# A change to a kernel

A Trainium2 kernel in Tile for eight cores. Each change is traced through the code before it is run; then its result is given, and at the end why.

## The inputs

From the reference program:

~~~python
kernel_name = 'mk_adj_resnorm_d1_adj_r2_5f6a17'
_drawn_inputs = setup_float32
def setup_float32(seed: int=0):
    np.random.seed(seed)
    _w = jnp.asarray
    def _rec_inputs():
        import jax
        import jax.numpy as jnp
        _gk = jax.random.key(0)
        x = -9.806e-05 + 1 * jax.random.normal(jax.random.fold_in(_gk, 1), (2048, 128), jnp.float32)
        _a = jax.random.bernoulli(jax.random.fold_in(_gk, 2), 0.00195312, (2048, 2048))
        _a = jnp.logical_or(_a, jnp.swapaxes(_a, -1, -2))
        _a = jnp.logical_or(_a, jnp.eye(2048, dtype=bool))
        _af = _a.astype(jnp.float32)
        _af = _af * jax.random.uniform(jax.random.fold_in(_gk, 3), (2048, 2048), jnp.float32, 0.05, 1)
        adj = _af
        return (x, adj)
    x, adj = _rec_inputs()
    def _L0_gnn_setup():
        import jax, jax.numpy as jnp
        import numpy as np
        N_NODE = 2048
        N_FEA_IN = 128
        N_FEA_OUT = 128
        key = jax.random.key(0)
        k_x, k_a, k_w, k_att = jax.random.split(key, 4)
        stdv_w = 1.0 / np.sqrt(N_FEA_OUT)
        stdv_a = 1.0 / np.sqrt(2 * N_FEA_OUT)
        X = jax.random.normal(k_x, (N_NODE, N_FEA_IN), dtype=jnp.float32)
        A = jax.random.uniform(k_a, (N_NODE, N_NODE), dtype=jnp.float32)
        W = jax.random.uniform(k_w, (N_FEA_IN, N_FEA_OUT), minval=-stdv_w, maxval=stdv_w, dtype=jnp.float32)
        a = jax.random.uniform(k_att, (1, 2 * N_FEA_OUT), minval=-stdv_a, maxval=stdv_a, dtype=jnp.float32)
        return {'X': X, 'A': A, 'W': W, 'a': a}
    _L0_gnn_all = _L0_gnn_setup()
    _L0_gnn_in = {k: v for k, v in _L0_gnn_all.items() if k in ('W', 'a')}
    del _L0_gnn_all
    return {'x': x, 'adj': adj, 'L0_gnn_W': _L0_gnn_in['W'], 'L0_gnn_a': _L0_gnn_in['a']}
def setup_float32(seed=0):
    import zlib
    import numpy as np
    out = dict(_drawn_inputs(seed))
    spreads = {}
    factors = {}
    for name, (base, spread) in spreads.items():
        noise = np.random.default_rng([zlib.crc32(name.encode()), seed]).standard_normal(out[name].shape)
        drawn = base * np.exp(spread * noise) if base else spread * noise
        out[name] = jnp.asarray(drawn.astype(out[name].dtype))
    for name, factor in factors.items():
        out[name] = (out[name] * factor).astype(out[name].dtype)
    return out
def setup_inputs():
    return {k: jnp.asarray(v).astype(jnp.bfloat16) for k, v in setup_float32(0).items()}
~~~

## The kernel

This version passes the check below.

~~~python
import concourse.bass as bass
from concourse import mybir
from concourse.masks import make_identity
F32 = mybir.dt.float32
BF16 = mybir.dt.bfloat16
ALU = mybir.AluOpType
ACT = mybir.ActivationFunctionType
N, F, P, C = 2048, 128, 128, 8
NT = N // P
R = N // C
GROUP = [list(range(8))]
def input_shard_spec():
    return {"adj": (("core_a", "core_b", "hbm"), None)}
def kernel(tc, ins, outs):
    nc = tc.nc
    x, adj, w, a = ins["x"], ins["adj"], ins["L0_gnn_W"], ins["L0_gnn_a"]
    out = outs[0]
    pid = nc.sync.partition_id()
    with (
        tc.sbuf_pool(name="const", bufs=1) as cp,
        tc.sbuf_pool(name="work", bufs=3) as wp,
        tc.sbuf_pool(name="att", bufs=6) as ap,
        tc.psum_pool(name="pb", bufs=6) as pb,
        tc.psum_pool(name="pT", bufs=1) as pT,
        tc.psum_pool(name="pH", bufs=1) as pH,
    ):
        nc.scalar.preload_act_table_set("natural_log_exp_and_others")
        ident = cp.tile([P, P], BF16, name="ident")
        make_identity(nc, ident[:])
        ones = cp.tile([P, P], BF16, name="ones")
        nc.gpsimd.memset(ones[:], 1.0)
        tiny = cp.tile([P, 1], F32, name="tiny")
        nc.gpsimd.memset(tiny[:], 1.2e-38)
        eps = cp.tile([P, 1], F32, name="eps")
        nc.gpsimd.memset(eps[:], 1e-5)
        w_sb = cp.tile([P, F], BF16, name="w_sb")
        a_sb = cp.tile([P, 2 * F], BF16, name="a_sb")
        x_sb = cp.tile([P, NT, F], BF16, name="x_sb")
        a_rows = [cp.tile([P, N], BF16, name=f"a_rows{h}") for h in range(2)]
        xo = cp.tile([P, 2, F], BF16, name="xo")
        xv = x[:, :].rearrange("(r p h) f -> p r (h f)", p=P, h=2)
        xs = x_sb[:].rearrange("p (r h) f -> p r (h f)", h=2)
        av = adj[:, :].rearrange("(p h) k -> p h k", h=2)
        nc.sync.dma_start(out=xs[:, 0:4, :], in_=xv[:, 0:4, :])
        nc.scalar.dma_start(out=a_sb[:], in_=a[0:1, :].broadcast_to([P, 2 * F]))
        nc.sync.dma_start(out=w_sb[:], in_=w[:, :])
        nc.scalar.dma_start(out=xs[:, 4:8, :], in_=xv[:, 4:8, :])
        nc.sync.dma_start(out=a_rows[0][:, 0:1024], in_=av[:, 0, 0:1024])
        nc.sync.dma_start(out=a_rows[0][:, 1024:2048], in_=av[:, 0, 1024:2048])
        nc.sync.dma_start(out=a_rows[1][:], in_=av[:, 1, :])
        nc.sync.dma_start(out=xo[:], in_=x[bass.ds(pid * R, R), :].rearrange("(p h) f -> p h f", h=2))
        warm = cp.tile([P, 512], BF16, name="warm")
        nc.vector.memset(warm[:], 1.0)
        wa = cp.tile([P, 2], F32, name="wa")
        scr = cp.tile([P, 2, F], F32, name="scr")
        wac_b = cp.tile([P, P], BF16, name="wac_b")
        war_b = cp.tile([P, P], BF16, name="war_b")
        wab = cp.tile([P, 2], BF16, name="wab")
        xT = cp.tile([P, NT, P], BF16, name="xT")
        vb = cp.tile([P, N], BF16, name="vb")
        r1 = cp.tile([P, NT], F32, name="r1")
        wk = cp.tile([P, NT], F32, name="wk")
        vj = cp.tile([P, NT], F32, name="vj")
        s_ps = pT.tile([P, NT, 2], F32, name="T")
        def heat(n):
            dummy = pb.tile([P, 512], F32, name="bank")
            for _ in range(n):
                nc.tensor.matmul(dummy[:], lhsT=warm[:, 0:P], rhs=warm[:], start=True, stop=True)
        def x_flip(q):
            tp = pb.tile([P, 4, P], BF16, name="bank")
            for t in range(4):
                nc.tensor.transpose(tp[:, t, :], x_sb[:, 4 * q + t, :], ident[:])
            return tp
        def x_take(q, tp):
            dst = xT[:, 4 * q:4 * q + 4, :]
            nc.vector.tensor_copy(dst, tp[:])
        def wa_half(i):
            sl = slice(F, 2 * F) if i == 0 else slice(0, F)
            nc.vector.scalar_tensor_tensor(
                out=scr[:, i, :], in0=w_sb[:], scalar=1.0, in1=a_sb[:, sl],
                op0=ALU.mult, op1=ALU.mult, accum_out=wa[:, i:i + 1])
        def s_mm(q):
            for t in range(4 * q, 4 * q + 4):
                nc.tensor.matmul(s_ps[:, t, :], lhsT=xT[:, t, :], rhs=wab[:], start=True, stop=True)
        def v_mm(q):
            vps = pb.tile([P, 512], F32, name="bank")
            nc.tensor.matmul(vps[:], lhsT=wac_b[:], rhs=xT[:, 4 * q:4 * q + 4, :].rearrange("p t f -> p (t f)"), start=True, stop=True)
            nc.scalar.activation(vb[:, 512 * q:512 * q + 512], vps[:], ACT.Exp, scale=0.99)
        def r_exp(sl):
            nc.scalar.activation(r1[:, sl], s_ps[:, sl, 0], ACT.Exp)
            nc.scalar.activation(wk[:, sl], s_ps[:, sl, 0], ACT.Exp, scale=0.01)
        aT = cp.tile([P, 2, NT, P], BF16, name="aT")
        def a_col(h, t):
            r, hh = divmod(t, 2)
            return a_rows[h][:, R * r + hh:R * r + hh + 2 * P - 1:2]
        def load_aT(h, q, eng):
            tp = pb.tile([P, 4, P], BF16, name="bank")
            for t in range(4):
                nc.tensor.transpose(tp[:, t, :], a_col(h, 4 * q + t), ident[:])
            if eng == 0:
                nc.vector.tensor_copy(aT[:, h, 4 * q:4 * q + 4, :], tp[:])
            elif eng == 2:
                nc.vector.tensor_copy(aT[:, h, 4 * q:4 * q + 4, :], tp[:])
            else:
                nc.scalar.copy(aT[:, h, 4 * q:4 * q + 4, :], tp[:])
        g = cp.tile([P, NT, N], BF16, name="g")
        def g_first(q):
            sl = slice(512 * q, 512 * q + 512)
            nc.vector.tensor_scalar(g[:, 0, sl], vb[:, sl], r1[:, 0:1], wk[:, 0:1], op0=ALU.mult, op1=ALU.max)
        xw = cp.tile([P, NT, F], BF16, name="xw")
        def load_xw(q):
            xp = pb.tile([P, 4, F], F32, name="bank")
            for t in range(4):
                nc.tensor.matmul(xp[:, t, :], lhsT=xT[:, 4 * q + t, :], rhs=w_sb[:], start=True, stop=True)
            nc.scalar.copy(xw[:, 4 * q:4 * q + 4, :], xp[:])
        order = tc.manual_schedule(engines={mybir.EngineType.PE})
        order.__enter__()
        with tc.manual_schedule(engines={mybir.EngineType.DVE, mybir.EngineType.Activation}):
            heat(4)
            t0, t1 = x_flip(0), x_flip(1)
            wa_half(1)
            nc.scalar.activation(wac_b[:], ones[:], ACT.Copy, scale=wa[:, 1:2])
            x_take(0, t0)
            x_take(1, t1)
            wa_half(0)
            nc.vector.tensor_copy(wab[:], wa[:])
            v_mm(0)
            v_mm(1)
            t2, t3 = x_flip(2), x_flip(3)
            x_take(2, t2)
            x_take(3, t3)
            s_mm(0)
            r_exp(slice(0, 4))
            load_aT(0, 0, 1)
            g_first(0)
            v_mm(2)
            v_mm(3)
            g_first(1)
            s_mm(1)
            s_mm(2)
            s_mm(3)
            r_exp(slice(4, 16))
            g_first(2)
            g_first(3)
            nc.scalar.activation(vj[:], s_ps[:, :, 1], ACT.Exp, scale=0.99)
            nc.vector.tensor_scalar(war_b[:], ones[:], wa[:, 0:1], None, op0=ALU.mult)
        def own_rows():
            tp = pb.tile([P, 2, P], BF16, name="bank")
            for h in range(2):
                nc.tensor.transpose(tp[:, h, :], xo[:, h, :], ident[:])
            nc.scalar.copy(xoT[:], tp[:])
        def own_exps():
            so = pb.tile([P, 2 + R], F32, name="bank")
            for h in range(2):
                nc.tensor.matmul(so[:, h:h + 1], lhsT=xoT[:, h, :], rhs=wab[:, 0:1], start=True, stop=True)
            nc.tensor.matmul(so[:, 2:2 + R], lhsT=war_b[:], rhs=xoT[:].rearrange("p h f -> p (h f)"), start=True, stop=True)
            nc.scalar.activation(wi[:], so[:, 0:2], ACT.Exp, scale=0.01)
            nc.scalar.activation(ub[:].rearrange("p h f -> p (h f)"), so[:, 2:2 + R], ACT.Exp, scale=0.99)
        xoT = cp.tile([P, 2, P], BF16, name="xoT")
        wi = cp.tile([P, 2], F32, name="wi")
        ub = cp.tile([P, 2, P], BF16, name="ub")
        extra = {(0, 11): lambda: load_aT(0, 1, 1), (1, 0): lambda: load_aT(0, 2, 1), (2, 0): lambda: load_aT(0, 3, 1),
                 (3, 0): own_rows, (4, 0): own_exps}
        for q in range(4):
            extra[(5 + 2 * q, 0)] = lambda q=q: load_aT(1, q, 1)
            extra[(6 + 2 * q, 0)] = lambda q=q: load_xw(q)
        nps0 = [pb.tile([P, 4, P], F32, name="bank") for _ in range(4)]
        for k in range(NT):
            if k > 0:
                nc.vector.tensor_scalar(g[:, k, :], vb[:], r1[:, k:k + 1], wk[:, k:k + 1], op0=ALU.mult, op1=ALU.max)
            for j in range(NT):
                nc.tensor.matmul(nps0[j // 4][:, j % 4, :], lhsT=g[:, k, j * P:(j + 1) * P], rhs=aT[:, 0, k, :],
                                 start=(k == 0 and j % 4 == 0), stop=(k == NT - 1), skip_group_check=True)
                if (k, j) in extra:
                    extra[(k, j)]()
        gt = [cp.tile([P, NT, P], BF16, name=f"gt{h}") for h in range(2)]
        for h in range(2):
            for j in range(NT):
                nc.gpsimd.tensor_scalar(gt[h][:, j, :], ub[:, h, :], vj[:, j:j + 1], 1.0, op0=ALU.mult, op1=ALU.max)
        T_ps = [None, None]
        tm = [None, None]
        def att(h, j0, n, nps):
            sq = wp.tile([P, 4, P], F32, name="sq")[:, 0:n, :]
            nc.scalar.activation(sq, nps, ACT.Square)
            nc.scalar.activation(sq, sq, ACT.Ln, bias=tiny[:])
            e = wp.tile([P, 4, P], BF16, name="e")[:, 0:n, :]
            nc.scalar.activation(e, sq, ACT.Exp, scale=-1.0)
            gn = wp.tile([P, 4, P], BF16, name="gn")[:, 0:n, :]
            nc.vector.tensor_tensor(gn, nps, gt[h][:, j0:j0 + n, :], op=ALU.mult)
            at = ap.tile([P, 4, P], BF16, name="at")
            nc.vector.tensor_tensor(at[:, 0:n, :], gn, e, op=ALU.mult)
            return at
        def add_T(h, j0, n, at):
            for jj in range(n):
                j = j0 + jj
                nc.tensor.matmul(T_ps[h][:], lhsT=at[:, jj, :], rhs=xw[:, j, :], start=(j == 0), stop=(j == NT - 1))
        def num1(j0, n):
            nps = pb.tile([P, 4, P], F32, name="bank")
            for jj in range(n):
                j = j0 + jj
                for k in range(NT):
                    nc.tensor.matmul(nps[:, jj, :], lhsT=g[:, k, j * P:(j + 1) * P], rhs=aT[:, 1, k, :],
                                     start=(k == 0), stop=(k == NT - 1))
            return att(1, j0, n, nps[:, 0:n, :])
        tall = [cp.tile([P, C, F], BF16, name=f"tall{h}") for h in range(2)]
        every = cp.tile([P, C, 2 * F], BF16, name="every")
        with tc.collective(replica_groups=GROUP, shared_outs=[tall[0][:], tall[1][:], every[:]], sems=3) as cc:
            def send_T(h):
                tm[h] = cp.tile([P, F], BF16, name=f"tm{h}")
                nc.vector.tensor_scalar(tm[h][:], T_ps[h][:], wi[:, h:h + 1], None, op0=ALU.mult)
                inc = cc.remote_dma_broadcast_einops(tall[h][:], tm[h][:], remote_sem=cc.sems[h], repeat="R p f -> S p R f")
                cc.wait_inc(cc.sems[h], inc, acquire=[tall[h][:]])
            def add_H(h):
                for m in range(2):
                    if h == 0:
                        nc.tensor.matmul(H[m][:], lhsT=ident[:], rhs=xo[:, m, :], start=True, stop=False, skip_group_check=True)
                    for r in range(C):
                        nc.tensor.matmul(H[m][:], lhsT=aT[:, m, 2 * r + h, :], rhs=tall[h][:, r, :],
                                         start=False, stop=(h == 1 and r == C - 1), skip_group_check=True)
            T_ps[0] = pT.tile([P, F], F32, name="T")
            a0 = [att(0, 4 * q, 4, nps0[q][:]) for q in range(4)]
            b0 = num1(0, 4)
            add_T(0, 0, 4, a0[0])
            add_T(0, 4, 4, a0[1])
            b1 = num1(4, 4)
            add_T(0, 8, 4, a0[2])
            add_T(0, 12, 4, a0[3])
            send_T(0)
            b2 = num1(8, 4)
            T_ps[1] = pT.tile([P, F], F32, name="T")
            add_T(1, 0, 4, b0)
            b3 = num1(12, 2)
            add_T(1, 4, 4, b1)
            b4 = num1(14, 1)
            add_T(1, 8, 4, b2)
            b5 = num1(15, 1)
            add_T(1, 12, 2, b3)
            H = [pH.tile([P, F], F32, name="H"), pb.tile([P, F], F32, name="bank")]
            add_H(0)
            add_T(1, 14, 1, b4)
            add_T(1, 15, 1, b5)
            send_T(1)
            heat(7)
            add_H(1)
            order.__exit__(None, None, None)
            st = cp.tile([P, 2, 6], F32, name="st")
            mv = cp.tile([P, 2, 2], F32, name="mv")
            rs = cp.tile([P, 2], F32, name="rs")
            ob = cp.tile([P, 2, F], BF16, name="ob")
            for h in range(2):
                nc.vector.bn_stats(st[:, h, :], H[h][:])
                nc.vector.bn_aggr(mv[:, h, :], st[:, h, :])
                nc.scalar.activation(rs[:, h:h + 1], mv[:, h, 1:2], ACT.Ln, bias=eps[:])
                nc.scalar.activation(rs[:, h:h + 1], rs[:, h:h + 1], ACT.Exp, scale=-0.5)
                nc.vector.tensor_scalar(ob[:, h, :], H[h][:], mv[:, h, 0:1], rs[:, h:h + 1], op0=ALU.subtract, op1=ALU.mult)
            inc = cc.remote_dma_broadcast_einops(every[:], ob[:].rearrange("p h f -> p (h f)"), remote_sem=cc.sems[2], repeat="R p f -> S p R f")
            cc.wait_inc(cc.sems[2], inc, acquire=[every[:]])
        nc.sync.dma_start(out=out[:, :].rearrange("(r p h) f -> p r (h f)", p=P, h=2), in_=every[:])
~~~

## The check

Each version is built for the chip and then run in the instruction-level simulator with its race detector on. The run must end, and the outputs must be finite and agree with the reference within bounds. A version can fail by a data race, a semaphore race, a deadlock, NaN or inf, wrong values, a read of memory that it has not written, or a refusal by the build. The simulator fills memory that was never written with NaN and refuses most reads of bytes that still belong to an earlier tile. Tile gives a tile its slot at its first write; tiles of one tag take their slots in the order in which the code first writes them, while other ready work may be reordered; a deadlock over slots is found when the kernel is built.

## Change 1, to the kernel above

~~~diff
--- before.py
+++ after.py
@@ -1,28 +1,27 @@
-import concourse.bass as bass
 from concourse import mybir
 from concourse.masks import make_identity
 F32 = mybir.dt.float32
 BF16 = mybir.dt.bfloat16
 ALU = mybir.AluOpType
 ACT = mybir.ActivationFunctionType
+ENG = mybir.EngineType
 N, F, P, C = 2048, 128, 128, 8
 NT = N // P
 R = N // C
+PK = 136
 GROUP = [list(range(8))]
 def input_shard_spec():
-    return {"adj": (("core_a", "core_b", "hbm"), None)}
+    return {"adj": (("core_a", "core_b", "hbm"), None), "x": (("core_a", "core_b", "hbm"), None)}
 def kernel(tc, ins, outs):
     nc = tc.nc
     x, adj, w, a = ins["x"], ins["adj"], ins["L0_gnn_W"], ins["L0_gnn_a"]
     out = outs[0]
-    pid = nc.sync.partition_id()
     with (
         tc.sbuf_pool(name="const", bufs=1) as cp,
         tc.sbuf_pool(name="work", bufs=3) as wp,
         tc.sbuf_pool(name="att", bufs=6) as ap,
-        tc.psum_pool(name="pb", bufs=6) as pb,
+        tc.psum_pool(name="pb", bufs=7) as pb,
         tc.psum_pool(name="pT", bufs=1) as pT,
-        tc.psum_pool(name="pH", bufs=1) as pH,
     ):
         nc.scalar.preload_act_table_set("natural_log_exp_and_others")
         ident = cp.tile([P, P], BF16, name="ident")
@@ -33,152 +32,62 @@
         nc.gpsimd.memset(tiny[:], 1.2e-38)
         eps = cp.tile([P, 1], F32, name="eps")
         nc.gpsimd.memset(eps[:], 1e-5)
+        warm = cp.tile([P, 512], BF16, name="warm")
+        nc.vector.memset(warm[:], 1.0)
         w_sb = cp.tile([P, F], BF16, name="w_sb")
         a_sb = cp.tile([P, 2 * F], BF16, name="a_sb")
-        x_sb = cp.tile([P, NT, F], BF16, name="x_sb")
         a_rows = [cp.tile([P, N], BF16, name=f"a_rows{h}") for h in range(2)]
         xo = cp.tile([P, 2, F], BF16, name="xo")
-        xv = x[:, :].rearrange("(r p h) f -> p r (h f)", p=P, h=2)
-        xs = x_sb[:].rearrange("p (r h) f -> p r (h f)", h=2)
         av = adj[:, :].rearrange("(p h) k -> p h k", h=2)
-        nc.sync.dma_start(out=xs[:, 0:4, :], in_=xv[:, 0:4, :])
+        nc.sync.dma_start(out=w_sb[:], in_=w[:, :])
         nc.scalar.dma_start(out=a_sb[:], in_=a[0:1, :].broadcast_to([P, 2 * F]))
-        nc.sync.dma_start(out=w_sb[:], in_=w[:, :])
-        nc.scalar.dma_start(out=xs[:, 4:8, :], in_=xv[:, 4:8, :])
+        nc.sync.dma_start(out=xo[:], in_=x[:, :].rearrange("(p h) f -> p h f", h=2))
         nc.sync.dma_start(out=a_rows[0][:, 0:1024], in_=av[:, 0, 0:1024])
         nc.sync.dma_start(out=a_rows[0][:, 1024:2048], in_=av[:, 0, 1024:2048])
-        nc.sync.dma_start(out=a_rows[1][:], in_=av[:, 1, :])
-        nc.sync.dma_start(out=xo[:], in_=x[bass.ds(pid * R, R), :].rearrange("(p h) f -> p h f", h=2))
-        warm = cp.tile([P, 512], BF16, name="warm")
-        nc.vector.memset(warm[:], 1.0)
+        nc.sync.dma_start(out=a_rows[1][:, 0:1024], in_=av[:, 1, 0:1024])
         wa = cp.tile([P, 2], F32, name="wa")
         scr = cp.tile([P, 2, F], F32, name="scr")
         wac_b = cp.tile([P, P], BF16, name="wac_b")
         war_b = cp.tile([P, P], BF16, name="war_b")
         wab = cp.tile([P, 2], BF16, name="wab")
-        xT = cp.tile([P, NT, P], BF16, name="xT")
-        vb = cp.tile([P, N], BF16, name="vb")
-        r1 = cp.tile([P, NT], F32, name="r1")
-        wk = cp.tile([P, NT], F32, name="wk")
-        vj = cp.tile([P, NT], F32, name="vj")
-        s_ps = pT.tile([P, NT, 2], F32, name="T")
-        def heat(n):
+        xoT = cp.tile([P, 2, P], BF16, name="xoT")
+        mine = cp.tile([P, 2, PK], BF16, name="mine")
+        gall = cp.tile([P, 2, C, PK], BF16, name="gall")
+        wi = cp.tile([P, 2], F32, name="wi")
+        ub = cp.tile([P, 2, P], BF16, name="ub")
+        xwo = cp.tile([P, 2, F], BF16, name="xwo")
+        xw = cp.tile([P, C, 2 * F], BF16, name="xw")
+        aT = cp.tile([P, 2, NT, P], BF16, name="aT")
+        g = cp.tile([P, NT, N], BF16, name="g")
+        gt = [cp.tile([P, NT, P], BF16, name=f"gt{h}") for h in range(2)]
+        tall = [cp.tile([P, C, F], BF16, name=f"tall{h}") for h in range(2)]
+        every = cp.tile([P, C, 2 * F], BF16, name="every")
+        v_all = gall[:].rearrange("p h r c -> p (h r) c")
+        f_all = v_all[:, :, P:P + 6].bitcast(F32)
+        f_own = mine[:, :, P:P + 6].bitcast(F32)
+        def heat(n, width=512):
             dummy = pb.tile([P, 512], F32, name="bank")
             for _ in range(n):
-                nc.tensor.matmul(dummy[:], lhsT=warm[:, 0:P], rhs=warm[:], start=True, stop=True)
-        def x_flip(q):
-            tp = pb.tile([P, 4, P], BF16, name="bank")
-            for t in range(4):
-                nc.tensor.transpose(tp[:, t, :], x_sb[:, 4 * q + t, :], ident[:])
-            return tp
-        def x_take(q, tp):
-            dst = xT[:, 4 * q:4 * q + 4, :]
-            nc.vector.tensor_copy(dst, tp[:])
+                nc.tensor.matmul(dummy[:, 0:width], lhsT=warm[:, 0:P], rhs=warm[:, 0:width], start=True, stop=True)
         def wa_half(i):
             sl = slice(F, 2 * F) if i == 0 else slice(0, F)
             nc.vector.scalar_tensor_tensor(
                 out=scr[:, i, :], in0=w_sb[:], scalar=1.0, in1=a_sb[:, sl],
                 op0=ALU.mult, op1=ALU.mult, accum_out=wa[:, i:i + 1])
-        def s_mm(q):
-            for t in range(4 * q, 4 * q + 4):
-                nc.tensor.matmul(s_ps[:, t, :], lhsT=xT[:, t, :], rhs=wab[:], start=True, stop=True)
-        def v_mm(q):
-            vps = pb.tile([P, 512], F32, name="bank")
-            nc.tensor.matmul(vps[:], lhsT=wac_b[:], rhs=xT[:, 4 * q:4 * q + 4, :].rearrange("p t f -> p (t f)"), start=True, stop=True)
-            nc.scalar.activation(vb[:, 512 * q:512 * q + 512], vps[:], ACT.Exp, scale=0.99)
-        def r_exp(sl):
-            nc.scalar.activation(r1[:, sl], s_ps[:, sl, 0], ACT.Exp)
-            nc.scalar.activation(wk[:, sl], s_ps[:, sl, 0], ACT.Exp, scale=0.01)
-        aT = cp.tile([P, 2, NT, P], BF16, name="aT")
         def a_col(h, t):
-            r, hh = divmod(t, 2)
+            hh, r = divmod(t, C)
             return a_rows[h][:, R * r + hh:R * r + hh + 2 * P - 1:2]
         def load_aT(h, q, eng):
-            tp = pb.tile([P, 4, P], BF16, name="bank")
-            for t in range(4):
-                nc.tensor.transpose(tp[:, t, :], a_col(h, 4 * q + t), ident[:])
-            if eng == 0:
-                nc.vector.tensor_copy(aT[:, h, 4 * q:4 * q + 4, :], tp[:])
-            elif eng == 2:
-                nc.vector.tensor_copy(aT[:, h, 4 * q:4 * q + 4, :], tp[:])
-            else:
-                nc.scalar.copy(aT[:, h, 4 * q:4 * q + 4, :], tp[:])
-        g = cp.tile([P, NT, N], BF16, name="g")
-        def g_first(q):
-            sl = slice(512 * q, 512 * q + 512)
-            nc.vector.tensor_scalar(g[:, 0, sl], vb[:, sl], r1[:, 0:1], wk[:, 0:1], op0=ALU.mult, op1=ALU.max)
-        xw = cp.tile([P, NT, F], BF16, name="xw")
-        def load_xw(q):
-            xp = pb.tile([P, 4, F], F32, name="bank")
-            for t in range(4):
-                nc.tensor.matmul(xp[:, t, :], lhsT=xT[:, 4 * q + t, :], rhs=w_sb[:], start=True, stop=True)
-            nc.scalar.copy(xw[:, 4 * q:4 * q + 4, :], xp[:])
-        order = tc.manual_schedule(engines={mybir.EngineType.PE})
-        order.__enter__()
-        with tc.manual_schedule(engines={mybir.EngineType.DVE, mybir.EngineType.Activation}):
-            heat(4)
-            t0, t1 = x_flip(0), x_flip(1)
-            wa_half(1)
-            nc.scalar.activation(wac_b[:], ones[:], ACT.Copy, scale=wa[:, 1:2])
-            x_take(0, t0)
-            x_take(1, t1)
-            wa_half(0)
-            nc.vector.tensor_copy(wab[:], wa[:])
-            v_mm(0)
-            v_mm(1)
-            t2, t3 = x_flip(2), x_flip(3)
-            x_take(2, t2)
-            x_take(3, t3)
-            s_mm(0)
-            r_exp(slice(0, 4))
-            load_aT(0, 0, 1)
-            g_first(0)
-            v_mm(2)
-            v_mm(3)
-            g_first(1)
-            s_mm(1)
-            s_mm(2)
-            s_mm(3)
-            r_exp(slice(4, 16))
-            g_first(2)
-            g_first(3)
-            nc.scalar.activation(vj[:], s_ps[:, :, 1], ACT.Exp, scale=0.99)
-            nc.vector.tensor_scalar(war_b[:], ones[:], wa[:, 0:1], None, op0=ALU.mult)
-        def own_rows():
-            tp = pb.tile([P, 2, P], BF16, name="bank")
-            for h in range(2):
-                nc.tensor.transpose(tp[:, h, :], xo[:, h, :], ident[:])
-            nc.scalar.copy(xoT[:], tp[:])
-        def own_exps():
-            so = pb.tile([P, 2 + R], F32, name="bank")
-            for h in range(2):
-                nc.tensor.matmul(so[:, h:h + 1], lhsT=xoT[:, h, :], rhs=wab[:, 0:1], start=True, stop=True)
-            nc.tensor.matmul(so[:, 2:2 + R], lhsT=war_b[:], rhs=xoT[:].rearrange("p h f -> p (h f)"), start=True, stop=True)
-            nc.scalar.activation(wi[:], so[:, 0:2], ACT.Exp, scale=0.01)
-            nc.scalar.activation(ub[:].rearrange("p h f -> p (h f)"), so[:, 2:2 + R], ACT.Exp, scale=0.99)
-        xoT = cp.tile([P, 2, P], BF16, name="xoT")
-        wi = cp.tile([P, 2], F32, name="wi")
-        ub = cp.tile([P, 2, P], BF16, name="ub")
-        extra = {(0, 11): lambda: load_aT(0, 1, 1), (1, 0): lambda: load_aT(0, 2, 1), (2, 0): lambda: load_aT(0, 3, 1),
-                 (3, 0): own_rows, (4, 0): own_exps}
-        for q in range(4):
-            extra[(5 + 2 * q, 0)] = lambda q=q: load_aT(1, q, 1)
-            extra[(6 + 2 * q, 0)] = lambda q=q: load_xw(q)
-        nps0 = [pb.tile([P, 4, P], F32, name="bank") for _ in range(4)]
-        for k in range(NT):
-            if k > 0:
-                nc.vector.tensor_scalar(g[:, k, :], vb[:], r1[:, k:k + 1], wk[:, k:k + 1], op0=ALU.mult, op1=ALU.max)
-            for j in range(NT):
-                nc.tensor.matmul(nps0[j // 4][:, j % 4, :], lhsT=g[:, k, j * P:(j + 1) * P], rhs=aT[:, 0, k, :],
-                                 start=(k == 0 and j % 4 == 0), stop=(k == NT - 1), skip_group_check=True)
-                if (k, j) in extra:
-                    extra[(k, j)]()
-        gt = [cp.tile([P, NT, P], BF16, name=f"gt{h}") for h in range(2)]
-        for h in range(2):
-            for j in range(NT):
-                nc.gpsimd.tensor_scalar(gt[h][:, j, :], ub[:, h, :], vj[:, j:j + 1], 1.0, op0=ALU.mult, op1=ALU.max)
-        T_ps = [None, None]
-        tm = [None, None]
+            tp = pb.tile([P, 2, 2, P], BF16, name="bank")
+            r0 = 2 * q
+            for hh in range(2):
+                for r in range(2):
+                    nc.tensor.transpose(tp[:, hh, r, :], a_col(h, C * hh + r0 + r), ident[:])
+            dst = aT[:, h].rearrange("p (hh r) i -> p hh r i", hh=2)[:, :, r0:r0 + 2, :]
+            nc.vector.tensor_copy(dst, tp[:]) if eng == 0 else nc.scalar.copy(dst, tp[:])
+        def g_part(k, lo, hi):
+            nc.vector.tensor_scalar(g[:, k, P * lo:P * hi].rearrange("p (t c) -> p t c", c=P), v_all[:, lo:hi, 0:P],
+                                    f_all[:, k, 0:1], f_all[:, k, 1:2], op0=ALU.mult, op1=ALU.max)
         def att(h, j0, n, nps):
             sq = wp.tile([P, 4, P], F32, name="sq")[:, 0:n, :]
             nc.scalar.activation(sq, nps, ACT.Square)
@@ -190,10 +99,12 @@
             at = ap.tile([P, 4, P], BF16, name="at")
             nc.vector.tensor_tensor(at[:, 0:n, :], gn, e, op=ALU.mult)
             return at
+        T_ps = [None, None]
         def add_T(h, j0, n, at):
             for jj in range(n):
                 j = j0 + jj
-                nc.tensor.matmul(T_ps[h][:], lhsT=at[:, jj, :], rhs=xw[:, j, :], start=(j == 0), stop=(j == NT - 1))
+                hh, r = divmod(j, C)
+                nc.tensor.matmul(T_ps[h][:], lhsT=at[:, jj, :], rhs=xw[:, r, hh * F:hh * F + F], start=(j == 0), stop=(j == NT - 1))
         def num1(j0, n):
             nps = pb.tile([P, 4, P], F32, name="bank")
             for jj in range(n):
@@ -202,20 +113,83 @@
                     nc.tensor.matmul(nps[:, jj, :], lhsT=g[:, k, j * P:(j + 1) * P], rhs=aT[:, 1, k, :],
                                      start=(k == 0), stop=(k == NT - 1))
             return att(1, j0, n, nps[:, 0:n, :])
-        tall = [cp.tile([P, C, F], BF16, name=f"tall{h}") for h in range(2)]
-        every = cp.tile([P, C, 2 * F], BF16, name="every")
-        with tc.collective(replica_groups=GROUP, shared_outs=[tall[0][:], tall[1][:], every[:]], sems=3) as cc:
+        with (
+            tc.collective(replica_groups=GROUP, shared_outs=[gall[:], xw[:], tall[0][:], tall[1][:], every[:]], sems=7) as cc,
+            tc.manual_schedule(engines={ENG.PE}),
+        ):
+            sems = iter(cc.sems)
+            def send(dst, src):
+                sem = next(sems)
+                inc = cc.remote_dma_broadcast_einops(dst, src, remote_sem=sem, repeat="R p f -> S p R f")
+                cc.wait_inc(sem, inc, acquire=[dst])
+            with tc.manual_schedule(engines={ENG.DVE, ENG.Activation}):
+                heat(5)
+                tp = pb.tile([P, 2, P], BF16, name="bank")
+                for h in range(2):
+                    nc.tensor.transpose(tp[:, h, :], xo[:, h, :], ident[:])
+                wa_half(1)
+                nc.scalar.activation(wac_b[:], ones[:], ACT.Copy, scale=wa[:, 1:2])
+                wa_half(0)
+                nc.vector.tensor_copy(wab[:], wa[:])
+                nc.vector.tensor_copy(xoT[:], tp[:])
+                nc.vector.tensor_scalar(war_b[:], ones[:], wa[:, 0:1], None, op0=ALU.mult)
+                heat(1)
+                s_ps = pb.tile([P, 2, 2], F32, name="bank")
+                for h in range(2):
+                    nc.tensor.matmul(s_ps[:, h, :], lhsT=xoT[:, h, :], rhs=wab[:], start=True, stop=True)
+                v_ps = pb.tile([P, 2, P], F32, name="bank")
+                nc.tensor.matmul(v_ps[:].rearrange("p h f -> p (h f)"), lhsT=wac_b[:], rhs=xoT[:].rearrange("p h f -> p (h f)"), start=True, stop=True)
+                nc.scalar.activation(f_own[:, :, 0:1], s_ps[:, :, 0:1], ACT.Exp)
+                nc.scalar.activation(f_own[:, :, 1:2], s_ps[:, :, 0:1], ACT.Exp, scale=0.01)
+                nc.scalar.activation(f_own[:, :, 2:3], s_ps[:, :, 1:2], ACT.Exp, scale=0.99)
+                for h in range(2):
+                    nc.scalar.activation(mine[:, h, 0:P], v_ps[:, h, :], ACT.Exp, scale=0.99)
+                    send(gall[:, h], mine[:, h, :])
+                nc.scalar.dma_start(out=a_rows[1][:, 1024:2048], in_=av[:, 1, 1024:2048])
+                u_ps = pb.tile([P, 2, P], F32, name="bank")
+                nc.tensor.matmul(u_ps[:].rearrange("p h f -> p (h f)"), lhsT=war_b[:], rhs=xoT[:].rearrange("p h f -> p (h f)"), start=True, stop=True)
+                nc.scalar.activation(ub[:], u_ps[:], ACT.Exp, scale=0.99)
+                nc.scalar.activation(wi[:], s_ps[:, :, 0], ACT.Exp, scale=0.01)
+                load_aT(0, 0, 0)
+                xw_ps = pb.tile([P, 2, F], F32, name="bank")
+                for h in range(2):
+                    nc.tensor.matmul(xw_ps[:, h, :], lhsT=xoT[:, h, :], rhs=w_sb[:], start=True, stop=True)
+                nc.scalar.copy(xwo[:], xw_ps[:])
+                send(xw[:], xwo[:].rearrange("p h f -> p (h f)"))
+                load_aT(0, 1, 0)
+                load_aT(0, 2, 0)
+                load_aT(0, 3, 1)
+                load_aT(1, 0, 1)
+                load_aT(1, 1, 1)
+                for lo in (0, C):
+                    for k in range(2):
+                        g_part(k, lo, lo + C)
+            nps0 = [pb.tile([P, 4, P], F32, name="bank") for _ in range(4)]
+            def num0(k, js):
+                for j in js:
+                    nc.tensor.matmul(nps0[j // 4][:, j % 4, :], lhsT=g[:, k, j * P:(j + 1) * P], rhs=aT[:, 0, k, :],
+                                     start=(k == 0 and j % 4 == 0), stop=(k == NT - 1), skip_group_check=True)
+            for lo in (0, C):
+                for k in range(2):
+                    num0(k, range(lo, lo + C))
+            for k in range(2, NT):
+                g_part(k, 0, NT)
+                num0(k, range(NT))
+                if k in (4, 6):
+                    load_aT(1, k // 2, 1)
+            for h in range(2):
+                for j in range(NT):
+                    nc.gpsimd.tensor_scalar(gt[h][:, j, :], ub[:, h, :], f_all[:, j, 2:3], 1.0, op0=ALU.mult, op1=ALU.max)
             def send_T(h):
-                tm[h] = cp.tile([P, F], BF16, name=f"tm{h}")
-                nc.vector.tensor_scalar(tm[h][:], T_ps[h][:], wi[:, h:h + 1], None, op0=ALU.mult)
-                inc = cc.remote_dma_broadcast_einops(tall[h][:], tm[h][:], remote_sem=cc.sems[h], repeat="R p f -> S p R f")
-                cc.wait_inc(cc.sems[h], inc, acquire=[tall[h][:]])
+                tm = cp.tile([P, F], BF16, name=f"tm{h}")
+                nc.vector.tensor_scalar(tm[:], T_ps[h][:], wi[:, h:h + 1], None, op0=ALU.mult)
+                send(tall[h][:], tm[:])
             def add_H(h):
                 for m in range(2):
                     if h == 0:
                         nc.tensor.matmul(H[m][:], lhsT=ident[:], rhs=xo[:, m, :], start=True, stop=False, skip_group_check=True)
                     for r in range(C):
-                        nc.tensor.matmul(H[m][:], lhsT=aT[:, m, 2 * r + h, :], rhs=tall[h][:, r, :],
+                        nc.tensor.matmul(H[m][:], lhsT=aT[:, m, C * h + r, :], rhs=tall[h][:, r, :],
                                          start=False, stop=(h == 1 and r == C - 1), skip_group_check=True)
             T_ps[0] = pT.tile([P, F], F32, name="T")
             a0 = [att(0, 4 * q, 4, nps0[q][:]) for q in range(4)]
@@ -228,31 +202,32 @@
             send_T(0)
             b2 = num1(8, 4)
             T_ps[1] = pT.tile([P, F], F32, name="T")
+            b3 = num1(12, 2)
+            b4 = num1(14, 1)
+            b5 = num1(15, 1)
             add_T(1, 0, 4, b0)
-            b3 = num1(12, 2)
             add_T(1, 4, 4, b1)
-            b4 = num1(14, 1)
             add_T(1, 8, 4, b2)
-            b5 = num1(15, 1)
             add_T(1, 12, 2, b3)
-            H = [pH.tile([P, F], F32, name="H"), pb.tile([P, F], F32, name="bank")]
-            add_H(0)
             add_T(1, 14, 1, b4)
             add_T(1, 15, 1, b5)
             send_T(1)
-            heat(7)
+            H = [pb.tile([P, F], F32, name="bank") for _ in range(2)]
+            add_H(0)
+            heat(3)
             add_H(1)
-            order.__exit__(None, None, None)
             st = cp.tile([P, 2, 6], F32, name="st")
             mv = cp.tile([P, 2, 2], F32, name="mv")
             rs = cp.tile([P, 2], F32, name="rs")
-            ob = cp.tile([P, 2, F], BF16, name="ob")
+            ob = [cp.tile([P, F], BF16, name=f"ob{h}") for h in range(2)]
+            with tc.manual_schedule(engines={ENG.DVE}):
+                for h in range(2):
+                    nc.vector.bn_stats(st[:, h, :], H[h][:])
+                    nc.vector.bn_aggr(mv[:, h, :], st[:, h, :])
+                    nc.scalar.activation(rs[:, h:h + 1], mv[:, h, 1:2], ACT.Ln, bias=eps[:])
+                    nc.scalar.activation(rs[:, h:h + 1], rs[:, h:h + 1], ACT.Exp, scale=-0.5)
+                for h in range(2):
+                    nc.vector.tensor_scalar(ob[h][:], H[h][:], mv[:, h, 0:1], rs[:, h:h + 1], op0=ALU.subtract, op1=ALU.mult)
             for h in range(2):
-                nc.vector.bn_stats(st[:, h, :], H[h][:])
-                nc.vector.bn_aggr(mv[:, h, :], st[:, h, :])
-                nc.scalar.activation(rs[:, h:h + 1], mv[:, h, 1:2], ACT.Ln, bias=eps[:])
-                nc.scalar.activation(rs[:, h:h + 1], rs[:, h:h + 1], ACT.Exp, scale=-0.5)
-                nc.vector.tensor_scalar(ob[:, h, :], H[h][:], mv[:, h, 0:1], rs[:, h:h + 1], op0=ALU.subtract, op1=ALU.mult)
-            inc = cc.remote_dma_broadcast_einops(every[:], ob[:].rearrange("p h f -> p (h f)"), remote_sem=cc.sems[2], repeat="R p f -> S p R f")
-            cc.wait_inc(cc.sems[2], inc, acquire=[every[:]])
+                send(every[:, :, h * F:h * F + F], ob[h][:])
         nc.sync.dma_start(out=out[:, :].rearrange("(r p h) f -> p r (h f)", p=P, h=2), in_=every[:])
~~~

### Trace

1. Hunks in order.
- Header: `bass` import and `pid` go; `ENG`, `PK = 136` come; `x` is sharded like `adj`.
- Pools: `pb` 6 to 7 banks, `pH` removed, `pT` stays at 1.
- Loads: `x_sb` goes; `xo` comes from the shard; the second half of `a_rows[1]` moves to the scalar queue.
- New tiles: `mine` [128,2,136], `gall` [128,2,8,136], `xwo`, `xw` [128,8,256], with views `v_all`, `f_all`, `f_own`.
- `a_col`, `load_aT`, `add_T`, `add_H` reindex node tiles as `C * hh + r`; `g_part` replaces the `vb`/`r1`/`wk` form.
- The collective opens early: `sems=7`, `send`, each core computing only its own exponentials and `xw`.
- Tail: `add_T(1, ...)` moves after all `num1`, `H` comes from `pb`, `ob` splits in two, with two final sends.

2. Names. Is `bass` still used? `bass.ds` was its only use and is removed. `x[:, :].rearrange("(p h) f -> p h f", h=2)` on a 256-row shard gives p = 128, matching `xo` [128,2,128]. Node of core r, partition p, half h is 256r+2p+h, as before.

3. PSUM banks. 7 + 1 = 8 of 8. Each "bank" tile is at most 512 fp32 = 2 KiB; `load_aT`'s is 2·2·128·2 = 1024 B. The sum fits exactly.

4. Column order. `a_col(h, 0)`: columns 0..254 step 2. t=9: hh=1, r=1, starts 257. t=15: starts 1793, stop 2048, last column 2047. `load_aT` with q=3: r0=6, tiles 6,7,14,15 go to `[:, :, 6:8, :]`, shape [128,2,2,128], equal to `tp`. All 16 tiles are covered over q=0..3.

5. Does `a_rows[1]` arrive before its read? `load_aT(1,0)` and `(1,1)` use r=0..3, columns 0..1023, loaded on sync. `load_aT(1,2)` and `(1,3)`, at k=4 and k=6, use 1024..2047, loaded by the scalar `dma_start` placed earlier in the code. Tile orders both through the tile, and `num1` comes after k=6.

6. Packed fields. `f_own = mine[:, :, P:P + 6].bitcast(F32)` starts at byte 256 with rows of 272 bytes, both multiples of 4, giving three fp32. `f_all` over `(h r)` is [128,16,3]. ACT writes columns 0, 1, 2 as exp(s0), exp(0.01·s0), exp(0.99·s1), replacing `r1`, `wk`, `vj`. `mine[:, h, 0:P]` gets exp(0.99·v), identical on all partitions because `wac_b` repeats one column. So `v_all[:, t, c]` is the value of node (t,c), and `f_all[:, k, :]` is per partition of tile k. `g_part(2, 0, 16)` writes 2048 columns as [16,128] from the same shape, with [P,1] scalars of one dtype: legal on DVE.

7. Is every byte of `mine` written before `send(gall[:, h], mine[:, h, :])`? Columns 0..127 are written by the Exp and 128..133 by the three field writes. Columns 134 and 135, four bytes per row and half, have no writer. The DMA copies them into `gall` as NaN fill. Who reads them there? `g_part` takes `v_all[:, lo:hi, 0:P]` and `f_all` columns 0 and 1; `gt` takes column 2. Nothing computes on 134..135, and `const` has one slot per name, so they are not an earlier tile's bytes. NaN cannot reach arithmetic or `every`. Whether the bare copy of padding is itself refused is not shown by the printed lines; this remains the main exposure.

8. Semaphores. Sends: two for `gall`, one for `xw`, two for `tall`, two for `every`: 7, and `next(sems)` gives each its own. No two waits share a count. Every core sends in the same program order, and no send depends on a peer's later one. Destinations are disjoint and written once, so no remote write meets an older read.

9. Write against send. `send(gall[:, 0], mine[:, 0, :])` runs while ACT writes `mine[:, 1, 0:P]`: different bytes. The field writes for both halves precede both sends, and the send depends on them through the tile.

10. Slots, early part, in first-write order: heat, xo transpose, heat, `s_ps`, `v_ps`, `u_ps`, `load_aT(0,0)` fill seven. `xw_ps` can take the first heat's bank. `load_aT(0,3)` may need the `s_ps` bank: its last reader, `wi`, precedes `xwo` on ACT, and `load_aT(0,3)`'s copy comes after both. DVE goes wa, wab, xoT, war_b, copies, `g_part`; PE follows the same sequence. No engine waits on something behind itself.

11. Slots, late part. `nps0` holds four; `load_aT(1,2)`, `(1,3)` use the other three. b0, b1, b2 make seven; b3 needs `nps0[0]`, freed by ACT and DVE work that needs `gt` from GpSimd but no later PE instruction. Tag `at`, six slots: a0 takes four, b0 and b1 the rest; b2..b5 reuse a0[0..3], whose `add_T(0, ...)` all precede `num1(8, 4)`. Moving `add_T(1, ...)` late therefore leaves exactly six live. `T_ps[1]` waits for `T_ps[0]`'s read in `send_T(0)`, which needs only earlier PE work. Two `H` and a heat follow once `b` banks drain.

12. Accumulation. `num0(0, range(0, 8))` has start at j=0 and 4, clearing one bank each; j=1..3 find the bits clear and overwrite. k=1 then adds; j=8 and 12 start the other banks afterwards. The Trainium skill's PSUM page gives this clearing per bank and quadrant. `s_ps`, `xw_ps` and `num1` finish each group before the next start, so clearing bits loses nothing. `H[0]`, `H[1]` are separate banks.

13. Values downstream. `xw[:, r, hh * F:hh * F + F]` with divmod(j,8) matches `xwo`'s halves. `aT[:, m, C * h + r, :]` pairs with `tall[h][:, r, :]`. `every[:, :, h * F:h * F + F]` matches the output's `(h f)`. GpSimd reads only SBUF in `gt`.

14. Weighing. Indices, slots, banks and semaphores agree. The riskiest access is the copy of columns 134..135 of `mine`; `v_all[:, lo:hi, 0:P]` and the six-column slice of `f_all` keep that padding out of every computation. The forecast is a pass, with a refusal of that padding read (G) as the main alternative.

Verdict before the run: it passes the check (chance of passing: 66 in 100).

### Result

The version read memory that it had not written, or went out of bounds.

~~~text
concourse.bass_interp.WorkerFailure: Worker process crashed during simulation: 1 (exit code 1), 3 (exit code 1), 7 (exit code 1), 8 (exit code 1)
Worker 1 raised RuntimeError: Attempt to read data for sbuf tensor mine_140 (id: 22) accessed memory that's partially uninitialized
(The other workers' errors are in this exception's `raised`, and on stderr.)
~~~

## Trying a fix

Step 7 named this exposure: `mine_140` is the tile `mine`, and the bytes not initialized are columns 134 and 135 of each half, which `send(gall[:, h], mine[:, h, :])` copies. Worker 1's message is printed; those of workers 3, 7 and 8 are not, likely the same. A writer before the send is needed.

~~~diff
--- before.py
+++ after.py
@@ -53,4 +53,5 @@
         xoT = cp.tile([P, 2, P], BF16, name="xoT")
         mine = cp.tile([P, 2, PK], BF16, name="mine")
+        nc.gpsimd.memset(mine[:, :, P + 6:PK], 0.0)
         gall = cp.tile([P, 2, C, PK], BF16, name="gall")
         wi = cp.tile([P, 2], F32, name="wi")
~~~

With 128 columns from the Exp, six from the field writes and two from the memset, all 136 columns of each half have a writer, and Tile orders the send after them. The memset shares no bytes with the ScalarE writes and takes no new slot or semaphore. `PK`, the views and the transfers stay as they were. The remaining risk is a later fault that the crash hid, in the late PSUM slots, the seven sends or the values. Chance of passing: 88 in 100.

The patched version produced NaN or inf.

~~~text
concourse.bass_interp.WorkerFailure: Worker process crashed during simulation: 1 (exit code 1), 5 (exit code 1), 6 (exit code 1), 7 (exit code 1)
Worker 1 raised bass_rust.NonfiniteError: mine_140 has 1 nan elements, 0.005744485294117647%
(The other workers' errors are in this exception's `raised`, and on stderr.)
~~~

### A second try, on top of the first

The first fault is gone; another one that it hid now shows. The printed percentage, 0.005744485294117647%, is 1 in 17408, and 17408 is 128·136: worker 1's source `mine[:, h, :]`, read as BF16 by a send. The change packs three fp32 fields in columns 128..133 through `bitcast(F32)`, so each field is read as two BF16 elements. The lower one holds mantissa bits, and when eight of them are all ones with a nonzero rest it reads as NaN, though the fp32 value is finite. The 384 fields of a half make a hit likely. The transfer needs a dtype under which every element is finite: with `mine` and `gall` declared F32, fields are whole, and a pair of BF16 exponentials takes its fp32 exponent from a finite value. Only the exponential columns are then viewed as BF16. Other sends carry real BF16 values.

~~~diff
--- before.py
+++ after.py
@@ -52,7 +52,7 @@
         wab = cp.tile([P, 2], BF16, name="wab")
         xoT = cp.tile([P, 2, P], BF16, name="xoT")
-        mine = cp.tile([P, 2, PK], BF16, name="mine")
-        nc.gpsimd.memset(mine[:, :, P + 6:PK], 0.0)
-        gall = cp.tile([P, 2, C, PK], BF16, name="gall")
+        mine = cp.tile([P, 2, PK // 2], F32, name="mine")
+        nc.gpsimd.memset(mine[:, :, P // 2 + 3:PK // 2], 0.0)
+        gall = cp.tile([P, 2, C, PK // 2], F32, name="gall")
         wi = cp.tile([P, 2], F32, name="wi")
         ub = cp.tile([P, 2, P], BF16, name="ub")
@@ -64,7 +64,8 @@
         tall = [cp.tile([P, C, F], BF16, name=f"tall{h}") for h in range(2)]
         every = cp.tile([P, C, 2 * F], BF16, name="every")
-        v_all = gall[:].rearrange("p h r c -> p (h r) c")
-        f_all = v_all[:, :, P:P + 6].bitcast(F32)
-        f_own = mine[:, :, P:P + 6].bitcast(F32)
+        v_all = gall[:].bitcast(BF16).rearrange("p h r c -> p (h r) c")
+        v_own = mine[:].bitcast(BF16)
+        f_all = gall[:].rearrange("p h r c -> p (h r) c")[:, :, P // 2:P // 2 + 3]
+        f_own = mine[:, :, P // 2:P // 2 + 3]
         def heat(n, width=512):
             dummy = pb.tile([P, 512], F32, name="bank")
@@ -145,5 +146,5 @@
                 nc.scalar.activation(f_own[:, :, 2:3], s_ps[:, :, 1:2], ACT.Exp, scale=0.99)
                 for h in range(2):
-                    nc.scalar.activation(mine[:, h, 0:P], v_ps[:, h, :], ACT.Exp, scale=0.99)
+                    nc.scalar.activation(v_own[:, h, 0:P], v_ps[:, h, :], ACT.Exp, scale=0.99)
                     send(gall[:, h], mine[:, h, :])
                 nc.scalar.dma_start(out=a_rows[1][:, 1024:2048], in_=av[:, 1, 1024:2048])
~~~

Each row still has 272 bytes: 64 words of paired exponentials, three fields and one zero word. All 68 words of a half are finite as fp32, so the send reads no NaN, and consumers read the same bytes at the same offsets. The new risk is the view from F32 to BF16, which no printed line had used, and a later fault that the two crashes hid. The tile sizes and semaphores are unchanged, which favours a pass. Chance of passing: 83 in 100.

The patched version passed the check.

The run confirms that the memset and the F32 declarations together satisfy the check; the patched version was not run on a chip. The F32 declarations were not run without the memset. No result used the padding, and every field and exponential keeps its bytes, so the patch quiets the check over the same program. It costs one small GpSimd write before the sends and gives up no part of the change.

## Why change 1 failed

Two rules of this check decide the case. The first is in its text: a version can fail by a read of memory that it has not written, here even when it is only a copy. The second shows in the second run: the operand of a send is tested for finite values under the dtype with which the send reads it, although a copy does no arithmetic on it.

Before the change no such row existed. `r1`, `wk` and `vj` were separate F32 tiles, computed on each core and never sent, and `vb` was a plain BF16 tile.

On a chip only stale padding would travel, and a plain copy under either dtype moves the same bytes. `g_part` reads columns 0:P and fields 0 and 1, and `gt` reads field 2, so by the code no result uses the padding or reads a field as BF16. Only the checker objects, in both runs.

The trace in hindsight. Step 7 went wrong, and step 14 carried the error into the forecast. Step 7 counted correctly and named the DMA that copies the two columns. It then asked who computes on the bytes in `gall`, and left open whether the copy itself is refused.

Its sentence "Whether the bare copy of padding is itself refused is not shown by the printed lines" is false. The check lists "a read of memory that it has not written" as a failure in itself, beside NaN. The source operand `mine[:, h, :]` set against the writes 0:128 and 128:134 settles the case before the run, with no schedule involved. The harmlessness argument is sound, but it answers the question about the chip and not the one about the check.

The second fault was missed altogether. Step 6 checked the alignment and the offsets of `bitcast(F32)` at the writers and readers, and did not ask under which dtype the send between them reads the same bytes. The patched version declares both ends of that send F32.

To carry over. When a change packs several fields into a padded row and sends the whole row by DMA, add up the bytes that each writer covers against the width of the source operand: under this check one unwritten padding element fails the copy even if no consumer reads it. Then ask what each element looks like under the dtype of the transfer: an fp32 field copied as BF16 can show a NaN that no value holds.
